# A change to a kernel

A Trainium2 kernel in Tile for eight cores. Each change is traced through the code before it is run; then its result is given, and at the end why.

## The inputs

From the reference program:

~~~python
kernel_name = 'mk_xattn_ffn_d1_seqx_r2_36c7b2'
~~~

The reference program's inputs, by name, type and shape, before any split over the cores:

~~~text
x: bfloat16 [32, 100, 512]
ctx_1024: bfloat16 [32, 722, 512]
L0_xattn_WQ: bfloat16 [512, 512]
L0_xattn_WK: bfloat16 [512, 512]
L0_xattn_WV: bfloat16 [512, 512]
L0_xattn_Wfc: bfloat16 [512, 512]
L0_xattn_bfc: bfloat16 [512]
L0_ffn_gate_w: bfloat16 [16, 512]
L0_ffn_Wg: bfloat16 [16, 1024, 512]
L0_ffn_Wu: bfloat16 [16, 1024, 512]
L0_ffn_Wd: bfloat16 [16, 512, 1024]
L0_ffn_Ws_g: bfloat16 [1024, 512]
L0_ffn_Ws_u: bfloat16 [1024, 512]
L0_ffn_Ws_d: bfloat16 [512, 1024]
~~~

## The kernel

This version passes the check below.

~~~python
import concourse.bass as bass
import concourse.tile as tile
from concourse import mybir
from concourse.masks import make_identity
from concourse.replica_groups import get_cc_xor_peer_info
BF = mybir.dt.bfloat16
F32 = mybir.dt.float32
ALU = mybir.AluOpType
ACT = mybir.ActivationFunctionType
AX = mybir.AxisListType.X
P = 128
NB = 4
T = 100
D = 512
DC = D // P
H = 16
DK = 32
E = 16
EL = 2
F = 1024
FC = F // P
CAP = 12
NT = NB * T
R = 8
SL = NB * CAP
NEG = -1e30
GROUP = [list(range(8))]
SEGS = [(0, 0, 0, 12, 0), (1, 0, 12, 4, 0), (1, 1, 0, 8, 4), (2, 1, 8, 8, 0), (2, 2, 0, 4, 8), (3, 2, 4, 12, 0)]
BLOCKS = {0: [0], 1: [0, 1], 2: [1, 2], 3: [2]}
def input_shard_spec():
    ax = ("core_a", "core_b", "hbm")
    return {
        "x": (ax, None, None),
        "ctx_1024": (ax, None, None),
        "L0_ffn_Wg": (ax, None, None),
        "L0_ffn_Wu": (ax, None, None),
        "L0_ffn_Wd": (ax, None, None),
    }
def kernel(tc, ins, outs):
    nc = tc.nc
    out = outs[0]
    x, ctx = ins["x"], ins["ctx_1024"]
    from contextlib import ExitStack
    es = ExitStack()
    with es:
        cp = es.enter_context(tc.tile_pool(name="const", bufs=1))
        wp = es.enter_context(tc.tile_pool(name="wts", bufs=1))
        ap = es.enter_context(tc.tile_pool(name="acts", bufs=1))
        sp = es.enter_context(tc.tile_pool(name="small", bufs=4))
        tp = es.enter_context(tc.tile_pool(name="tmp", bufs=3))
        att = ExitStack()
        aw = att.enter_context(tc.tile_pool(name="att", bufs=1))
        at = att.enter_context(tc.tile_pool(name="attmp", bufs=2))
        pp = es.enter_context(tc.tile_pool(name="ps", bufs=3, space=bass.MemoryType.PSUM))
        def ps(tag, shape, dt=F32):
            return pp.tile(shape, dt, name="ps_" + tag, tag=tag, bufs={"s": 2, "t": 2, "m": 2, "d": 2}[tag])
        xt = aw.tile([T, NB, D], BF, name="xt")
        ct = aw.tile([T, NB, D], BF, name="ct")
        bfc = cp.tile([T, D], BF, name="bfc")
        gw = cp.tile([E, D], BF, name="gw")
        nc.sync.dma_start(out=ct[:], in_=ctx[:, 0:T, :].rearrange("b t d -> t b d"))
        nc.scalar.dma_start(out=xt[:], in_=x[:, :, :].rearrange("b t d -> t b d"))
        def wload(name, src, rows, cols, wp=wp):
            t = wp.tile([P, cols // P, rows], BF, name=name)
            nc.sync.dma_start_transpose(out=t[:], in_=src)
            return t
        wk = wload("wk", ins["L0_xattn_WK"][:, :], D, D, aw)
        wq = wload("wq", ins["L0_xattn_WQ"][:, :], D, D, aw)
        wv = wload("wv", ins["L0_xattn_WV"][:, :], D, D, aw)
        nc.scalar.dma_start(out=bfc[:], in_=ins["L0_xattn_bfc"][:].unsqueeze(0).to_broadcast([T, D]))
        nc.scalar.dma_start(out=gw[:], in_=ins["L0_ffn_gate_w"][:, :])
        wfc = wload("wfc", ins["L0_xattn_Wfc"][:, :], D, D, aw)
        wsg = wload("wsg", ins["L0_ffn_Ws_g"][:, :], F, D)
        wsu = wload("wsu", ins["L0_ffn_Ws_u"][:, :], F, D)
        wsd = wload("wsd", ins["L0_ffn_Ws_d"][:, :], D, F)
        wg, wu, wd = [], [], []
        for e in range(EL):
            wg.append(wload("wg%d" % e, ins["L0_ffn_Wg"][e, :, :], F, D))
            wu.append(wload("wu%d" % e, ins["L0_ffn_Wu"][e, :, :], F, D))
        for e in range(EL):
            wd.append(wload("wd%d" % e, ins["L0_ffn_Wd"][e, :, :], D, F))
        zero = cp.tile([P, D], BF, name="zero")
        nc.vector.memset(zero[:].bitcast(F32), 0.0)
        ident = cp.tile([P, P], BF, name="ident")
        make_identity(nc, ident[:])
        mask = cp.tile([T, 4, T], BF, name="mask")
        nc.gpsimd.memset(mask[:], 0.0)
        nc.gpsimd.affine_select(out=mask[:], in_=mask[:], compare_op=ALU.is_ge, fill=NEG, base=0,
                                pattern=[[0, 4], [-1, T]], channel_multiplier=1)
        nhalf = cp.tile([T, NB], F32, name="nhalf")
        nc.vector.memset(nhalf[:], -0.5)
        onesP = cp.tile([P, T], F32, name="onesP")
        nc.vector.memset(onesP[:], 1.0)
        def stats(src, mv):
            st = sp.tile([T, 6], F32, name="st")
            nc.vector.bn_stats(st[:], src)
            nc.vector.bn_aggr(mv, st[:])
        def rstd_of(var, n):
            r = sp.tile([T, n], F32, name="rstd%d" % n)
            nc.vector.tensor_scalar(r[:], var, 1e-5, None, op0=ALU.add)
            nc.gpsimd.tensor_tensor(r[:], r[:], nhalf[:, :n], op=ALU.pow)
            return r
        man = ExitStack()
        man.enter_context(tc.manual_schedule(engines={mybir.EngineType.PE, mybir.EngineType.DVE, mybir.EngineType.Activation,
                                             mybir.EngineType.Pool}))
        kz = aw.tile([P, DC, 4, NT], BF, name="kz")
        for o in range(DC):
            (nc.vector if o < 2 else nc.gpsimd).memset(kz[:, o, :, :].bitcast(F32), 0.0)
        va = aw.tile([T, NB, H, DK + 1], BF, name="va")
        nc.gpsimd.memset(va[:, :, :, DK:DK + 1], 1.0)
        identf = cp.tile([P, P], F32, name="identf")
        make_identity(nc, identf[:])
        kT = aw.tile([P, DC, NT], BF, name="kT")
        qT = aw.tile([P, DC, NT], BF, name="qT")
        xT = aw.tile([P, DC, NT], BF, name="xT")
        cT = aw.tile([P, DC, NT], BF, name="cT")
        def warm(n, tag="s"):
            pz = ps(tag, [P, D])
            for _ in range(n):
                nc.tensor.matmul(pz[:], zero[:, 0:P], zero[:], start=True, stop=True)
        warm(7)
        for b in range(NB):
            pc = ps("t", [P, DC, T], BF)
            for c in range(DC):
                nc.tensor.transpose(pc[:, c, :], ct[:, b, c * P:(c + 1) * P], ident[:T, :T])
            nc.scalar.copy(cT[:, :, b * T:(b + 1) * T], pc[:])
        warm(2)
        mv1 = cp.tile([T, NB, 2], F32, name="mv1")
        rs1 = []
        def kz_copy(o):
            for i in range(4):
                s = slice(32 * i, 32 * i + 32)
                nc.vector.tensor_copy(kz[s, o, i, :], kT[s, o, :])
        def stats1(g):
            for b in (2 * g, 2 * g + 1):
                stats(xt[:, b, :], mv1[:, b, :])
            rs1.append(rstd_of(mv1[:, 2 * g:2 * g + 2, 1], 2))
        def norm1(b):
            xn = at.tile([T, D], BF, name="xn", bufs=4)
            nc.vector.tensor_scalar(xn[:], xt[:, b, :], mv1[:, b, 0:1], rs1[b // 2][:, b % 2:b % 2 + 1],
                                    op0=ALU.subtract, op1=ALU.mult)
            return xn
        def tr1(b, xn):
            px = ps("t", [P, DC, T], BF)
            for c in range(DC):
                nc.tensor.transpose(px[:, c, :], xn[:, c * P:(c + 1) * P], ident[:T, :T])
            nc.vector.tensor_copy(xT[:, :, b * T:(b + 1) * T], px[:])
        def st_v(b):
            pv = ps("d", [T, D])
            for c in range(DC):
                nc.tensor.matmul(pv[:], cT[:, c, b * T:(b + 1) * T], wv[:, c, :], start=c == 0, stop=c == DC - 1)
            nc.scalar.copy(va[:, b, :, 0:DK], pv[:].rearrange("p (h k) -> p h k", k=DK))
        stats1(0)
        stats1(1)
        for o in range(DC):
            pk = ps("m", [P, NT])
            for c in range(DC):
                nc.tensor.matmul(pk[:], wk[:, c, o * P:(o + 1) * P], cT[:, c, :], start=c == 0, stop=c == DC - 1)
            nc.scalar.copy(kT[:, o, :], pk[:])
        xn = [norm1(b) for b in range(NB)]
        for b in range(NB):
            tr1(b, xn[b])
        for o in range(DC):
            kz_copy(o)
        for o in range(DC):
            pq = ps("m", [P, NT])
            for c in range(DC):
                nc.tensor.matmul(pq[:], wq[:, c, o * P:(o + 1) * P], xT[:, c, :], start=c == 0, stop=c == DC - 1)
            nc.scalar.mul(qT[:, o, :], pq[:], DK ** -0.5)
        x1 = ap.tile([T, NB, D], F32, name="x1")
        for b in range(NB):
            nc.gpsimd.tensor_tensor(x1[:, b, :], xt[:, b, :], bfc[:], op=ALU.add)
        gwT = cp.tile([P, DC, E], F32, name="gwT")
        gsum = cp.tile([T, E], F32, name="gsum")
        ones = cp.tile([NB * E, T], F32, name="ones")
        nc.gpsimd.memset(ones[:], 1.0)
        jv = cp.tile([T, CAP], F32, name="jv")
        nc.gpsimd.iota(jv[:], pattern=[[1, CAP]], base=1, channel_multiplier=0, allow_small_or_imprecise_dtypes=True)
        wmat = ap.tile([T, NB, 2, EL, R, 16], BF, name="wmat")
        nc.gpsimd.memset(wmat[:].rearrange("p b k e r i -> p (b k e r i)").bitcast(F32), 0.0)
        hh = ap.tile([T, NB, D], BF, name="hh")
        hT = ap.tile([P, DC, NT], BF, name="hT")
        lg = ap.tile([T, NB, E], F32, name="lg")
        pex, pTs, yns, yTs, zs, rsb = {}, {}, {}, {}, {}, {}
        def st_a(b, o):
            bs = slice(b * T, (b + 1) * T)
            if o == 0:
                pex[b] = at.tile([T, H, T], BF, name="pex")
            s_ps = ps("s", [T, 4, T])
            nc.tensor.matmul(s_ps[:], ident[:T, :T], mask[:], start=True, stop=False)
            nc.tensor.matmul(s_ps[:], qT[:, o, bs], kz[:, o, :, bs], start=False, stop=True)
            nm = sp.tile([T, 4], F32, name="nm")
            nc.vector.tensor_reduce(nm[:], s_ps[:], axis=AX, op=ALU.max, negate=True)
            for i in range(4):
                nc.scalar.activation(pex[b][:, 4 * o + i, :], s_ps[:, i, :], ACT.Exp, bias=nm[:, i:i + 1])
        def st_b(b, g):
            if g == 0:
                pTs[b] = at.tile([T, H, T], BF, name="pT")
            pt = ps("t", [T, 8, T], BF)
            for h in range(8):
                nc.tensor.transpose(pt[:, h, :], pex[b][:, 8 * g + h, :], ident[:T, :T])
            nc.vector.tensor_copy(pTs[b][:, 8 * g:8 * g + 8, :], pt[:])
        def st_c(b, g):
            if g == 0:
                yns[b] = at.tile([T, H, DK], BF, name="yn")
            py = ps("m", [T, 8, DK + 1])
            for h in range(8):
                nc.tensor.matmul(py[:, h, :], pTs[b][:, 8 * g + h, :], va[:, b, 8 * g + h, :], start=True, stop=True)
            ri = sp.tile([T, 8], F32, name="ri")
            nc.vector.reciprocal(ri[:], py[:, :, DK])
            nc.vector.tensor_tensor(yns[b][:, 8 * g:8 * g + 8, :], py[:, :, 0:DK],
                                    ri[:].unsqueeze(2).to_broadcast([T, 8, DK]), op=ALU.mult)
        def st_d0(b):
            pyT = ps("d", [P, DC, T], BF)
            ynf = yns[b][:].rearrange("p h k -> p (h k)")
            for c in range(DC):
                nc.tensor.transpose(pyT[:, c, :], ynf[:, c * P:(c + 1) * P], ident[:T, :T])
            yTs[b] = at.tile([P, DC, T], BF, name="yT")
            nc.scalar.copy(yTs[b][:], pyT[:])
        def st_fc(b):
            pf = ps("d", [T, D])
            for c in range(DC):
                nc.tensor.matmul(pf[:], yTs[b][:, c, :], wfc[:, c, :], start=c == 0, stop=c == DC - 1)
            rsb[b] = pf
        def st_x1(b):
            nc.vector.tensor_tensor(x1[:, b, :], rsb[b][:], x1[:, b, :], op=ALU.add)
        def st_stat(b):
            mv = sp.tile([T, 2], F32, name="mv")
            stats(x1[:, b, :], mv[:])
            r = rstd_of(mv[:, 1:2], 1)
            rsb[b] = mv, r
        def st_ln(b):
            mv, r = rsb[b]
            nb = sp.tile([T, 1], F32, name="nb")
            nc.vector.scalar_tensor_tensor(nb[:], mv[:, 0:1], -1.0, r[:], op0=ALU.mult, op1=ALU.mult)
            nc.scalar.activation(hh[:, b, :], x1[:, b, :], ACT.Identity, bias=nb[:], scale=r[:])
            rsb[b] = r, nb
        def st_x1T(b):
            pxT = ps("d" if b < 1 else "s" if b < 3 else "t", [P, DC, T])
            for c in range(DC):
                nc.tensor.transpose(pxT[:, c, :], x1[:, b, c * P:(c + 1) * P], identf[:T, :T])
            zs[b] = at.tile([P, DC, T], F32, name="x1T", bufs=4)
            nc.scalar.copy(zs[b][:], pxT[:])
        def st_lg(b):
            pgl = ps("t", [T, E])
            for c in range(DC):
                nc.tensor.matmul(pgl[:], zs[b][:, c, :], gwT[:, c, :], start=c == 0, stop=c == DC - 1)
            r, nb = rsb[b]
            gm = sp.tile([T, E], F32, name="gm")
            nc.vector.tensor_scalar(gm[:], gsum[:], nb[:], None, op0=ALU.mult)
            nc.vector.scalar_tensor_tensor(lg[:, b, :], pgl[:], r[:], gm[:], op0=ALU.mult, op1=ALU.add)
        def st_hT(b):
            ph = ps("t", [P, DC, T], BF)
            for c in range(DC):
                nc.tensor.transpose(ph[:, c, :], hh[:, b, c * P:(c + 1) * P], ident[:T, :T])
            nc.scalar.copy(hT[:, :, b * T:(b + 1) * T], ph[:])
        def st_g():
            pg = ps("t", [P, DC, E], BF)
            for c in range(DC):
                nc.tensor.transpose(pg[:, c, :], gw[:, c * P:(c + 1) * P], ident[:E, :E])
            nc.vector.tensor_copy(gwT[:], pg[:])
            pg = ps("m", [T, E])
            for c in range(DC):
                nc.tensor.matmul(pg[:], onesP[:], gwT[:, c, :], start=c == 0, stop=c == DC - 1)
            nc.vector.tensor_copy(gsum[:], pg[:])
        hs = ap.tile([P, FC, NT], BF, name="hs")
        todo = [(pair, f) for pair in range(2) for f in range(FC)]
        pend_a, pend_d = [], []
        def up_pe(n):
            for _ in range(min(n, len(todo))):
                pair, f = todo.pop(0)
                ts = slice(pair * 2 * T, pair * 2 * T + 2 * T)
                fs = slice(f * P, (f + 1) * P)
                gu = ps("sm"[len(todo) % 2], [P, 2, 2 * T])
                for i, w in enumerate((wsg, wsu)):
                    for c in range(DC):
                        nc.tensor.matmul(gu[:, i, :], w[:, c, fs], hT[:, c, ts], start=c == 0, stop=c == DC - 1)
                pend_a.append((hs[:, f, ts], gu))
        def up_act(n):
            for _ in range(min(n, len(pend_a))):
                dst, gu = pend_a.pop(0)
                ga = tp.tile([P, 2 * T], BF, name="gs", bufs=6)
                nc.scalar.activation(ga[:], gu[:, 0, :], ACT.Gelu)
                pend_d.append((dst, ga, gu))
        def up_dve(n):
            for _ in range(min(n, len(pend_d))):
                dst, ga, gu = pend_d.pop(0)
                nc.vector.tensor_tensor(dst, ga[:], gu[:, 1, :], op=ALU.mult)
        def up(n):
            for _ in range(n):
                up_pe(1)
                up_act(1)
                up_dve(1)
        NU = 2 * NB
        def s_step(k):
            st_a(k // 2, 2 * (k % 2))
            st_a(k // 2, 2 * (k % 2) + 1)
        for k in range(NU - 1):
            s_step(k)
            if k < NB:
                st_v(k)
            if k == 0:
                st_g()
            b, odd = divmod(k, 2)
            if k >= 5 and odd:
                st_x1(b - 2)
            if k >= 2:
                st_c((k - 2) // 2, odd)
            if k >= 1:
                st_b((k - 1) // 2, (k - 1) % 2)
            if k >= 5 and odd:
                st_x1T(b - 2)
            if k >= 4 and not odd:
                st_fc(b - 2)
            if k >= 6 and not odd:
                st_stat(b - 3)
            if k >= 3 and odd:
                st_d0(b - 1)
        s_step(7)
        st_c(2, 1)
        st_b(3, 0)
        warm(3, "d")
        st_d0(2)
        st_c(3, 0)
        st_ln(0)
        st_b(3, 1)
        st_x1(1)
        st_fc(2)
        st_c(3, 1)
        st_x1T(1)
        st_hT(0)
        st_x1(2)
        st_d0(3)
        st_stat(1)
        st_x1T(2)
        st_stat(2)
        st_ln(1)
        st_fc(3)
        warm(2, "d")
        st_lg(0)
        st_hT(1)
        st_x1(3)
        st_stat(3)
        st_ln(2)
        up_pe(1)
        st_x1T(3)
        st_lg(1)
        up_pe(1)
        st_lg(2)
        st_hT(2)
        up_pe(1)
        st_ln(3)
        st_lg(3)
        up_pe(1)
        m = sp.tile([T, NB], F32, name="m")
        nc.vector.tensor_reduce(m[:], lg[:], axis=AX, op=ALU.max)
        nc.vector.tensor_tensor(lg[:], lg[:], m[:].unsqueeze(2).to_broadcast([T, NB, E]), op=ALU.subtract)
        ex = ap.tile([T, NB, E], F32, name="ex")
        nc.scalar.activation(ex[:], lg[:], ACT.Exp)
        st_hT(3)
        up_act(4)
        sm = sp.tile([T, NB], F32, name="sm")
        nc.vector.tensor_reduce(sm[:], ex[:], axis=AX, op=ALU.add)
        rs = sp.tile([T, NB], F32, name="rs")
        nc.vector.reciprocal(rs[:], sm[:])
        sc = ap.tile([T, NB, E], F32, name="sc")
        nc.vector.tensor_tensor(sc[:], ex[:], rs[:].unsqueeze(2).to_broadcast([T, NB, E]), op=ALU.mult)
        NE = NB * E
        pst = ps("d", [NE, T])
        nc.tensor.transpose(pst[:], sc[:].rearrange("p b e -> p (b e)"), identf[:T, :T])
        scT = ap.tile([NE, T], F32, name="scT")
        nc.vector.tensor_copy(scT[:], pst[:])
        m8a = sp.tile([NE, 8], F32, name="m8a")
        nc.vector.max(m8a[:], scT[:])
        sc2 = ap.tile([NE, T], F32, name="sc2")
        nc.vector.match_replace(sc2[:], m8a[:], scT[:], -1.0)
        up_dve(2)
        up_pe(2)
        up_act(2)
        m8b = sp.tile([NE, 8], F32, name="m8b")
        nc.vector.max(m8b[:], sc2[:])
        maskT = ap.tile([NE, T], F32, name="maskT")
        nc.vector.tensor_scalar(maskT[:], scT[:], m8b[:, 3:4], None, op0=ALU.is_ge)
        up_dve(1)
        posT = ap.tile([NE, T], F32, name="posT")
        nc.vector.tensor_tensor_scan(posT[:], ones[:], maskT[:], 0.0, op0=ALU.mult, op1=ALU.add)
        mposT = ap.tile([NE, T], BF, name="mposT")
        nc.vector.tensor_tensor(mposT[:], posT[:], maskT[:], op=ALU.mult)
        pmp = ps("d", [T, NE], BF)
        nc.tensor.transpose(pmp[:], mposT[:], ident[:NE, :NE])
        up_dve(2)
        up_pe(3)
        up_act(2)
        oh = ap.tile([T, NB, E, CAP], BF, name="oh")
        snd = ap.tile([P, R, EL, DC, NB, CAP], BF, name="snd")
        rcv = ap.tile([P, R, EL, DC, SL], BF, name="rcv")
        for b in range(NB):
            if b == 2:
                up_dve(1)
            nc.vector.tensor_tensor(oh[:, b, :, :], pmp[:, b * E:(b + 1) * E].unsqueeze(2).to_broadcast([T, E, CAP]),
                                    jv[:].unsqueeze(1).to_broadcast([T, E, CAP]), op=ALU.is_equal)
        for b in range(NB):
            for c2 in range(2):
                pd = ps("td"[c2], [P, 2, E * CAP])
                for c in range(2):
                    cc_ = 2 * c2 + c
                    nc.tensor.matmul(pd[:, c, :], hh[:, b, cc_ * P:(cc_ + 1) * P],
                                     oh[:, b, :, :].rearrange("p e j -> p (e j)"), start=True, stop=True)
                dst = snd[:, :, :, 2 * c2:2 * c2 + 2, b, :].rearrange("p s e c j -> p c (s e) j")
                src = pd[:].rearrange("p c (s j) -> p c s j", j=CAP)
                if c2:
                    nc.scalar.copy(dst, src)
                else:
                    nc.vector.tensor_copy(dst, src)
            up_dve(1)
            up_pe(1)
            up_act(1)
        att.close()
        fp = es.enter_context(tc.tile_pool(name="ffn", bufs=1))
        flat = rcv[:].rearrange("p r e c s -> p r (e c s)")
        with tc.collective(replica_groups=GROUP, shared_outs=[flat], sems=1) as cc:
            (sem0,) = cc.sems
            cc.remote_dma_broadcast_einops(flat, snd[:].rearrange("p r e c b j -> p r (e c b j)"),
                                           remote_sem=sem0, rearrange="R p S f -> S p R f")
            man.close()
            cc.wait_inc(sem0, 16, acquire=[rcv[:]])
        eos = [fp.tile([P, EL, D], BF, name="eos%d" % k) for k in range(3)]
        eor = [fp.tile([P, EL, D], BF, name="eor%d" % k) for k in range(3)]
        fin = [fp.tile([T, D], BF, name="fin%d" % b) for b in range(NB)]
        gat = [fp.tile([T, R, D], BF, name="gat%d" % b) for b in range(NB)]
        shared = [t[:] for t in eor] + [t[:] for t in gat]
        with tc.collective(replica_groups=GROUP, shared_outs=shared, sems=7) as cc:
            sem = list(cc.sems)
            wT = ap.tile([P, EL, 6, T], BF, name="wT")
            blk = {}
            n = 0
            for b in range(NB):
                for kk, k in enumerate(BLOCKS[b]):
                    blk[(b, k)] = n
                    n += 1
            for (b, k, i0, ni, j0) in SEGS:
                kk = BLOCKS[b].index(k)
                for e in range(EL):
                    nc.gpsimd.tensor_tensor(
                        wmat[:, b, kk, e, :, i0:i0 + ni],
                        oh[:, b, :, j0:j0 + ni].rearrange("p (r e) j -> p e r j", e=EL)[:, e, :, :],
                        sc[:, b, :].rearrange("p (r e) -> p e r", e=EL)[:, e, :].unsqueeze(2).to_broadcast([T, R, ni]),
                        op=ALU.mult)
            def ffn_up(wgt, wut, rhs_of, n, hdst, split):
                for f in range(FC):
                    fs = slice(f * P, (f + 1) * P)
                    g_ps, u_ps = ps("s", [P, n]), ps("m", [P, n])
                    for c in range(DC):
                        nc.tensor.matmul(g_ps[:], wgt[:, c, fs], rhs_of(c), start=c == 0, stop=c == DC - 1)
                    for c in range(DC):
                        nc.tensor.matmul(u_ps[:], wut[:, c, fs], rhs_of(c), start=c == 0, stop=c == DC - 1)
                    ga = tp.tile([P, NT], BF, name="ga")
                    nc.scalar.activation(ga[:, :n], g_ps[:], ACT.Gelu)
                    if split:
                        nc.vector.tensor_tensor(
                            hdst[:, f, :, :, :].rearrange("p k r i -> p r k i"),
                            ga[:, :n].rearrange("p (r k i) -> p r k i", r=R, k=3),
                            u_ps[:].rearrange("p (r k i) -> p r k i", r=R, k=3), op=ALU.mult)
                    else:
                        nc.vector.tensor_tensor(hdst[:, f, :], ga[:, :n], u_ps[:], op=ALU.mult)
            up_act(4)
            up_dve(4)
            up(2 * FC)
            for e in range(EL):
                pw = ps("t", [P, 6, T], BF)
                for (b, k), n in blk.items():
                    kk = BLOCKS[b].index(k)
                    nc.tensor.transpose(pw[:, n, :], wmat[:, b, kk, e, :, :].rearrange("p r i -> p (r i)"), ident[:T, :T])
                nc.vector.tensor_copy(wT[:, e, :, :], pw[:])
            def shared_down(b, po, stop):
                for f in range(FC):
                    nc.tensor.matmul(po[:], hs[:, f, b * T:(b + 1) * T], wsd[:, f, :], start=f == 0, stop=stop and f == FC - 1)
            for b in range(2):
                po = ps("t", [T, D])
                shared_down(b, po, True)
                nc.vector.tensor_tensor(x1[:, b, :], po[:], x1[:, b, :], op=ALU.add)
            he = [fp.tile([P, FC, 3, R, 16], BF, name="he%d" % e) for e in range(EL)]
            for e in range(EL):
                ffn_up(wg[e], wu[e], lambda c: rcv[:, :, e, c, :], R * SL, he[e], True)
            def expert_down(k):
                for e in range(EL):
                    pe2 = ps("t", [P, D])
                    for f in range(FC):
                        nc.tensor.matmul(pe2[:], he[e][:, f, k, :, :].rearrange("p r i -> p (r i)"), wd[e][:, f, :],
                                         start=f == 0, stop=f == FC - 1)
                    if e:
                        nc.scalar.copy(eos[k][:, e, :], pe2[:])
                    else:
                        nc.vector.tensor_copy(eos[k][:, e, :], pe2[:])
                cc.remote_dma_broadcast_einops(
                    eor[k][:].rearrange("p e d -> p (e d)"), eos[k][:].rearrange("p e d -> p (e d)"),
                    remote_sem=sem[k], rearrange="R (S p) f -> S (R p) f")
                cc.wait_inc(sem[k], 16, acquire=[eor[k][:]])
            ov = out.rearrange("(r b) t d -> b t r d", b=NB)
            pos = {}
            def combine(b):
                if b < 2:
                    pos[b] = ps("m", [T, D])
                last = (BLOCKS[b][-1], EL - 1)
                first = (BLOCKS[b][0], 0)
                for k in BLOCKS[b]:
                    for e in range(EL):
                        nc.tensor.matmul(pos[b][:], wT[:, e, blk[(b, k)], :], eor[k][:, e, :],
                                         start=b < 2 and (k, e) == first, stop=(k, e) == last)
                nc.vector.tensor_tensor(fin[b][:], pos[b][:], x1[:, b, :], op=ALU.add)
                peers = [get_cc_xor_peer_info(r, xor_bit=r) for r in range(1, R)]
                total = sum(bin(p.peer_dma_mask).count("1") for p in peers)
                for arm in tc.SwitchCoreId([mybir.EngineType.Pool, mybir.EngineType.SP], n=128):
                    r = arm.logical % R
                    if r:
                        peer = get_cc_xor_peer_info(arm.logical, xor_bit=r)
                        cc.remote_dma(gat[b][:, r, :], fin[b][:], remote_sem=sem[3 + b], pid=peer.peer_pid,
                                      routing_id=peer.peer_routing_id, dma_engine_mask=peer.peer_dma_mask)
                    else:
                        nc.sync.dma_start(out=ov[b][:, 0, :], in_=fin[b][:])
                        cc.wait_inc(sem[3 + b], total, acquire=[gat[b][:]])
                        nc.sync.dma_start(out=ov[b][:, 1:R, :], in_=gat[b][:, 1:R, :])
            expert_down(0)
            expert_down(1)
            combine(0)
            expert_down(2)
            combine(1)
            for b in (2, 3):
                pos[b] = ps("s", [T, D])
                shared_down(b, pos[b], False)
                combine(b)
~~~

## The check

Each version is built for the chip and then run in the instruction-level simulator with its race detector on. The run must end, and the outputs must be finite and agree with the reference within bounds. A version can fail by a data race, a semaphore race, a deadlock, NaN or inf, wrong values, a read of memory that it has not written, or a refusal by the build. The simulator fills memory that was never written with NaN and refuses most reads of bytes that still belong to an earlier tile. Tile gives a tile its slot at its first write; tiles of one tag take their slots in the order in which the code first writes them, while other ready work may be reordered; a deadlock over slots is found when the kernel is built. The race detector takes semaphore waits and drains, with what follows from them, as order. Queue order serves between TensorE's matmuls and transposes, except in the row-tile case below; on another engine it does not order a compute instruction's write after an earlier compute instruction's read, whatever the distance. It also counts as data races, when nothing orders them, two engines on one PSUM bank and 32-partition quadrant, reads included; two matmuls from different row tiles of one tiling mode into one bank and quadrant; and two Pool instructions in which different Q7 cores both read or both write the same 16 partitions, the cores being counted from each operand's start partition. A wait on an engine's compute instruction covers its earlier compute instructions. Most reads of SBUF or PSUM bytes last written under another tensor's name are refused, padding included.

## Change 1, to the kernel above

~~~diff
--- before.py
+++ after.py
@@ -58,8 +58,8 @@
         ct = aw.tile([T, NB, D], BF, name="ct")
         bfc = cp.tile([T, D], BF, name="bfc")
         gw = cp.tile([E, D], BF, name="gw")
-        nc.sync.dma_start(out=ct[:], in_=ctx[:, 0:T, :].rearrange("b t d -> t b d"))
-        nc.scalar.dma_start(out=xt[:], in_=x[:, :, :].rearrange("b t d -> t b d"))
+        nc.sync.dma_start(out=xt[:], in_=x[:, :, :].rearrange("b t d -> t b d"))
+        nc.scalar.dma_start(out=ct[:], in_=ctx[:, 0:T, :].rearrange("b t d -> t b d"))
         def wload(name, src, rows, cols, wp=wp):
             t = wp.tile([P, cols // P, rows], BF, name=name)
             nc.sync.dma_start_transpose(out=t[:], in_=src)
@@ -95,11 +95,9 @@
             st = sp.tile([T, 6], F32, name="st")
             nc.vector.bn_stats(st[:], src)
             nc.vector.bn_aggr(mv, st[:])
-        def rstd_of(var, n):
-            r = sp.tile([T, n], F32, name="rstd%d" % n)
-            nc.vector.tensor_scalar(r[:], var, 1e-5, None, op0=ALU.add)
-            nc.gpsimd.tensor_tensor(r[:], r[:], nhalf[:, :n], op=ALU.pow)
-            return r
+        def rstd_of(var, r, n):
+            nc.gpsimd.tensor_scalar(r, var, 1e-5, None, op0=ALU.add)
+            nc.gpsimd.tensor_tensor(r, r, nhalf[:, :n], op=ALU.pow)
         man = ExitStack()
         man.enter_context(tc.manual_schedule(engines={mybir.EngineType.PE, mybir.EngineType.DVE, mybir.EngineType.Activation,
                                              mybir.EngineType.Pool}))
@@ -134,7 +132,9 @@
         def stats1(g):
             for b in (2 * g, 2 * g + 1):
                 stats(xt[:, b, :], mv1[:, b, :])
-            rs1.append(rstd_of(mv1[:, 2 * g:2 * g + 2, 1], 2))
+            r = sp.tile([T, 2], F32, name="rstd2")
+            rstd_of(mv1[:, 2 * g:2 * g + 2, 1], r[:], 2)
+            rs1.append(r)
         def norm1(b):
             xn = at.tile([T, D], BF, name="xn", bufs=4)
             nc.vector.tensor_scalar(xn[:], xt[:, b, :], mv1[:, b, 0:1], rs1[b // 2][:, b % 2:b % 2 + 1],
@@ -224,17 +224,13 @@
             rsb[b] = pf
         def st_x1(b):
             nc.vector.tensor_tensor(x1[:, b, :], rsb[b][:], x1[:, b, :], op=ALU.add)
+        mv2 = cp.tile([T, NB, 2], F32, name="mv2")
+        r2 = cp.tile([T, NB], F32, name="r2")
         def st_stat(b):
-            mv = sp.tile([T, 2], F32, name="mv")
-            stats(x1[:, b, :], mv[:])
-            r = rstd_of(mv[:, 1:2], 1)
-            rsb[b] = mv, r
-        def st_ln(b):
-            mv, r = rsb[b]
-            nb = sp.tile([T, 1], F32, name="nb")
-            nc.vector.scalar_tensor_tensor(nb[:], mv[:, 0:1], -1.0, r[:], op0=ALU.mult, op1=ALU.mult)
-            nc.scalar.activation(hh[:, b, :], x1[:, b, :], ACT.Identity, bias=nb[:], scale=r[:])
-            rsb[b] = r, nb
+            stats(x1[:, b, :], mv2[:, b, :])
+            rstd_of(mv2[:, b, 1:2], r2[:, b:b + 1], 1)
+            nc.gpsimd.tensor_scalar(hh[:, b, :], x1[:, b, :], mv2[:, b, 0:1], r2[:, b:b + 1],
+                                    op0=ALU.subtract, op1=ALU.mult)
         def st_x1T(b):
             pxT = ps("d" if b < 1 else "s" if b < 3 else "t", [P, DC, T])
             for c in range(DC):
@@ -242,13 +238,12 @@
             zs[b] = at.tile([P, DC, T], F32, name="x1T", bufs=4)
             nc.scalar.copy(zs[b][:], pxT[:])
         def st_lg(b):
-            pgl = ps("t", [T, E])
+            pgl = ps("d", [T, E])
             for c in range(DC):
                 nc.tensor.matmul(pgl[:], zs[b][:, c, :], gwT[:, c, :], start=c == 0, stop=c == DC - 1)
-            r, nb = rsb[b]
-            gm = sp.tile([T, E], F32, name="gm")
-            nc.vector.tensor_scalar(gm[:], gsum[:], nb[:], None, op0=ALU.mult)
-            nc.vector.scalar_tensor_tensor(lg[:, b, :], pgl[:], r[:], gm[:], op0=ALU.mult, op1=ALU.add)
+            rsb[b] = pgl
+        def st_lgd(b):
+            nc.vector.scalar_tensor_tensor(lg[:, b, :], gsum[:], mv2[:, b, 0:1], rsb[b][:], op0=ALU.mult, op1=ALU.subtract)
         def st_hT(b):
             ph = ps("t", [P, DC, T], BF)
             for c in range(DC):
@@ -264,31 +259,41 @@
                 nc.tensor.matmul(pg[:], onesP[:], gwT[:, c, :], start=c == 0, stop=c == DC - 1)
             nc.vector.tensor_copy(gsum[:], pg[:])
         hs = ap.tile([P, FC, NT], BF, name="hs")
-        todo = [(pair, f) for pair in range(2) for f in range(FC)]
-        pend_a, pend_d = [], []
+        todo = [(pair, f, i) for pair in range(2) for f in range(FC) for i in range(2)]
+        pend_a, pend_d, cur = [], [], {}
         def up_pe(n):
             for _ in range(min(n, len(todo))):
-                pair, f = todo.pop(0)
+                pair, f, i = todo.pop(0)
                 ts = slice(pair * 2 * T, pair * 2 * T + 2 * T)
                 fs = slice(f * P, (f + 1) * P)
-                gu = ps("sm"[len(todo) % 2], [P, 2, 2 * T])
-                for i, w in enumerate((wsg, wsu)):
-                    for c in range(DC):
-                        nc.tensor.matmul(gu[:, i, :], w[:, c, fs], hT[:, c, ts], start=c == 0, stop=c == DC - 1)
-                pend_a.append((hs[:, f, ts], gu))
+                if i == 0:
+                    cur[0] = ps("sm"[f % 2], [P, 2, 2 * T])
+                gu = cur[0]
+                w = (wsg, wsu)[i]
+                for c in range(DC):
+                    nc.tensor.matmul(gu[:, i, :], w[:, c, fs], hT[:, c, ts], start=c == 0, stop=c == DC - 1)
+                if i:
+                    pend_a.append((hs[:, f, ts], gu))
         def up_act(n):
             for _ in range(min(n, len(pend_a))):
                 dst, gu = pend_a.pop(0)
-                ga = tp.tile([P, 2 * T], BF, name="gs", bufs=6)
+                ga = tp.tile([P, 2 * T], BF, name="gs", bufs=5)
                 nc.scalar.activation(ga[:], gu[:, 0, :], ACT.Gelu)
                 pend_d.append((dst, ga, gu))
         def up_dve(n):
             for _ in range(min(n, len(pend_d))):
                 dst, ga, gu = pend_d.pop(0)
                 nc.vector.tensor_tensor(dst, ga[:], gu[:, 1, :], op=ALU.mult)
+        def up_pool(n):
+            for _ in range(min(n, len(pend_a))):
+                up_act(1)
+                dst, ga, gu = pend_d.pop(0)
+                ub = tp.tile([P, 2 * T], BF, name="ub", bufs=2)
+                nc.scalar.copy(ub[:], gu[:, 1, :])
+                nc.gpsimd.tensor_tensor(dst, ga[:], ub[:], op=ALU.mult)
         def up(n):
             for _ in range(n):
-                up_pe(1)
+                up_pe(2)
                 up_act(1)
                 up_dve(1)
         NU = 2 * NB
@@ -310,55 +315,48 @@
                 st_b((k - 1) // 2, (k - 1) % 2)
             if k >= 5 and odd:
                 st_x1T(b - 2)
+                st_stat(b - 2)
             if k >= 4 and not odd:
                 st_fc(b - 2)
-            if k >= 6 and not odd:
-                st_stat(b - 3)
             if k >= 3 and odd:
                 st_d0(b - 1)
         s_step(7)
         st_c(2, 1)
         st_b(3, 0)
-        warm(3, "d")
+        st_hT(0)
+        st_lg(0)
+        st_x1(1)
         st_d0(2)
         st_c(3, 0)
-        st_ln(0)
         st_b(3, 1)
-        st_x1(1)
         st_fc(2)
+        st_x1T(1)
+        st_x1(2)
         st_c(3, 1)
-        st_x1T(1)
-        st_hT(0)
-        st_x1(2)
-        st_d0(3)
         st_stat(1)
         st_x1T(2)
         st_stat(2)
-        st_ln(1)
+        st_d0(3)
+        st_lg(1)
         st_fc(3)
-        warm(2, "d")
-        st_lg(0)
-        st_hT(1)
         st_x1(3)
         st_stat(3)
-        st_ln(2)
-        up_pe(1)
+        st_lg(2)
         st_x1T(3)
-        st_lg(1)
-        up_pe(1)
-        st_lg(2)
+        st_hT(1)
         st_hT(2)
-        up_pe(1)
-        st_ln(3)
         st_lg(3)
-        up_pe(1)
+        for b in range(NB):
+            st_lgd(b)
+        nc.vector.tensor_tensor(lg[:], lg[:], r2[:].unsqueeze(2).to_broadcast([T, NB, E]), op=ALU.mult)
         m = sp.tile([T, NB], F32, name="m")
-        nc.vector.tensor_reduce(m[:], lg[:], axis=AX, op=ALU.max)
+        nc.vector.tensor_reduce(m[:], lg[:], axis=AX, op=ALU.min)
         nc.vector.tensor_tensor(lg[:], lg[:], m[:].unsqueeze(2).to_broadcast([T, NB, E]), op=ALU.subtract)
         ex = ap.tile([T, NB, E], F32, name="ex")
-        nc.scalar.activation(ex[:], lg[:], ACT.Exp)
+        nc.scalar.activation(ex[:], lg[:], ACT.Exp, scale=-1.0)
+        up_pe(2)
         st_hT(3)
-        up_act(4)
+        up_pe(3)
         sm = sp.tile([T, NB], F32, name="sm")
         nc.vector.tensor_reduce(sm[:], ex[:], axis=AX, op=ALU.add)
         rs = sp.tile([T, NB], F32, name="rs")
@@ -366,7 +364,7 @@
         sc = ap.tile([T, NB, E], F32, name="sc")
         nc.vector.tensor_tensor(sc[:], ex[:], rs[:].unsqueeze(2).to_broadcast([T, NB, E]), op=ALU.mult)
         NE = NB * E
-        pst = ps("d", [NE, T])
+        pst = ps("t", [NE, T])
         nc.tensor.transpose(pst[:], sc[:].rearrange("p b e -> p (b e)"), identf[:T, :T])
         scT = ap.tile([NE, T], F32, name="scT")
         nc.vector.tensor_copy(scT[:], pst[:])
@@ -374,29 +372,26 @@
         nc.vector.max(m8a[:], scT[:])
         sc2 = ap.tile([NE, T], F32, name="sc2")
         nc.vector.match_replace(sc2[:], m8a[:], scT[:], -1.0)
-        up_dve(2)
+        up_pe(3)
+        up_pool(4)
         up_pe(2)
-        up_act(2)
+        up_pool(1)
         m8b = sp.tile([NE, 8], F32, name="m8b")
         nc.vector.max(m8b[:], sc2[:])
         maskT = ap.tile([NE, T], F32, name="maskT")
         nc.vector.tensor_scalar(maskT[:], scT[:], m8b[:, 3:4], None, op0=ALU.is_ge)
-        up_dve(1)
         posT = ap.tile([NE, T], F32, name="posT")
         nc.vector.tensor_tensor_scan(posT[:], ones[:], maskT[:], 0.0, op0=ALU.mult, op1=ALU.add)
         mposT = ap.tile([NE, T], BF, name="mposT")
         nc.vector.tensor_tensor(mposT[:], posT[:], maskT[:], op=ALU.mult)
-        pmp = ps("d", [T, NE], BF)
+        pmp = ps("t", [T, NE], BF)
         nc.tensor.transpose(pmp[:], mposT[:], ident[:NE, :NE])
-        up_dve(2)
-        up_pe(3)
-        up_act(2)
+        up_pe(2)
+        up_pool(1)
         oh = ap.tile([T, NB, E, CAP], BF, name="oh")
         snd = ap.tile([P, R, EL, DC, NB, CAP], BF, name="snd")
         rcv = ap.tile([P, R, EL, DC, SL], BF, name="rcv")
         for b in range(NB):
-            if b == 2:
-                up_dve(1)
             nc.vector.tensor_tensor(oh[:, b, :, :], pmp[:, b * E:(b + 1) * E].unsqueeze(2).to_broadcast([T, E, CAP]),
                                     jv[:].unsqueeze(1).to_broadcast([T, E, CAP]), op=ALU.is_equal)
         for b in range(NB):
@@ -408,13 +403,12 @@
                                      oh[:, b, :, :].rearrange("p e j -> p (e j)"), start=True, stop=True)
                 dst = snd[:, :, :, 2 * c2:2 * c2 + 2, b, :].rearrange("p s e c j -> p c (s e) j")
                 src = pd[:].rearrange("p c (s j) -> p c s j", j=CAP)
-                if c2:
+                if c2 or b == 3:
                     nc.scalar.copy(dst, src)
                 else:
                     nc.vector.tensor_copy(dst, src)
-            up_dve(1)
             up_pe(1)
-            up_act(1)
+        up_pool(2)
         att.close()
         fp = es.enter_context(tc.tile_pool(name="ffn", bufs=1))
         flat = rcv[:].rearrange("p r e c s -> p r (e c s)")
@@ -426,10 +420,12 @@
             cc.wait_inc(sem0, 16, acquire=[rcv[:]])
         eos = [fp.tile([P, EL, D], BF, name="eos%d" % k) for k in range(3)]
         eor = [fp.tile([P, EL, D], BF, name="eor%d" % k) for k in range(3)]
-        fin = [fp.tile([T, D], BF, name="fin%d" % b) for b in range(NB)]
-        gat = [fp.tile([T, R, D], BF, name="gat%d" % b) for b in range(NB)]
+        fin = [fp.tile([T, D], BF, name="fin%d" % b) for b in range(NB - 1)]
+        fin += [fp.tile([T, D // 2], BF, name="fin3%d" % h) for h in range(2)]
+        gat = [fp.tile([T, R, D], BF, name="gat%d" % b) for b in range(NB - 1)]
+        gat += [fp.tile([T, R, D // 2], BF, name="gat3%d" % h) for h in range(2)]
         shared = [t[:] for t in eor] + [t[:] for t in gat]
-        with tc.collective(replica_groups=GROUP, shared_outs=shared, sems=7) as cc:
+        with tc.collective(replica_groups=GROUP, shared_outs=shared, sems=8) as cc:
             sem = list(cc.sems)
             wT = ap.tile([P, EL, 6, T], BF, name="wT")
             blk = {}
@@ -466,18 +462,20 @@
             up_act(4)
             up_dve(4)
             up(2 * FC)
+            assert not todo and not pend_a and not pend_d
             for e in range(EL):
                 pw = ps("t", [P, 6, T], BF)
                 for (b, k), n in blk.items():
                     kk = BLOCKS[b].index(k)
                     nc.tensor.transpose(pw[:, n, :], wmat[:, b, kk, e, :, :].rearrange("p r i -> p (r i)"), ident[:T, :T])
                 nc.vector.tensor_copy(wT[:, e, :, :], pw[:])
-            def shared_down(b, po, stop):
+            def shared_down(b, po, cols):
                 for f in range(FC):
-                    nc.tensor.matmul(po[:], hs[:, f, b * T:(b + 1) * T], wsd[:, f, :], start=f == 0, stop=stop and f == FC - 1)
+                    nc.tensor.matmul(po[:, cols], hs[:, f, b * T:(b + 1) * T], wsd[:, f, cols], start=f == 0,
+                                     stop=b < 2 and f == FC - 1)
             for b in range(2):
                 po = ps("t", [T, D])
-                shared_down(b, po, True)
+                shared_down(b, po, slice(0, D))
                 nc.vector.tensor_tensor(x1[:, b, :], po[:], x1[:, b, :], op=ALU.add)
             he = [fp.tile([P, FC, 3, R, 16], BF, name="he%d" % e) for e in range(EL)]
             for e in range(EL):
@@ -498,34 +496,39 @@
                 cc.wait_inc(sem[k], 16, acquire=[eor[k][:]])
             ov = out.rearrange("(r b) t d -> b t r d", b=NB)
             pos = {}
-            def combine(b):
+            def combine(b, q, cols):
                 if b < 2:
                     pos[b] = ps("m", [T, D])
                 last = (BLOCKS[b][-1], EL - 1)
                 first = (BLOCKS[b][0], 0)
                 for k in BLOCKS[b]:
                     for e in range(EL):
-                        nc.tensor.matmul(pos[b][:], wT[:, e, blk[(b, k)], :], eor[k][:, e, :],
+                        nc.tensor.matmul(pos[b][:, cols], wT[:, e, blk[(b, k)], :], eor[k][:, e, cols],
                                          start=b < 2 and (k, e) == first, stop=(k, e) == last)
-                nc.vector.tensor_tensor(fin[b][:], pos[b][:], x1[:, b, :], op=ALU.add)
+                nc.vector.tensor_tensor(fin[q][:], pos[b][:, cols], x1[:, b, cols], op=ALU.add)
                 peers = [get_cc_xor_peer_info(r, xor_bit=r) for r in range(1, R)]
                 total = sum(bin(p.peer_dma_mask).count("1") for p in peers)
                 for arm in tc.SwitchCoreId([mybir.EngineType.Pool, mybir.EngineType.SP], n=128):
                     r = arm.logical % R
                     if r:
                         peer = get_cc_xor_peer_info(arm.logical, xor_bit=r)
-                        cc.remote_dma(gat[b][:, r, :], fin[b][:], remote_sem=sem[3 + b], pid=peer.peer_pid,
+                        cc.remote_dma(gat[q][:, r, :], fin[q][:], remote_sem=sem[3 + q], pid=peer.peer_pid,
                                       routing_id=peer.peer_routing_id, dma_engine_mask=peer.peer_dma_mask)
                     else:
-                        nc.sync.dma_start(out=ov[b][:, 0, :], in_=fin[b][:])
-                        cc.wait_inc(sem[3 + b], total, acquire=[gat[b][:]])
-                        nc.sync.dma_start(out=ov[b][:, 1:R, :], in_=gat[b][:, 1:R, :])
+                        nc.sync.dma_start(out=ov[b][:, 0, cols], in_=fin[q][:])
+                        cc.wait_inc(sem[3 + q], total, acquire=[gat[q][:]])
+                        nc.sync.dma_start(out=ov[b][:, 1:R, cols], in_=gat[q][:, 1:R, :])
+            full = slice(0, D)
             expert_down(0)
             expert_down(1)
-            combine(0)
+            combine(0, 0, full)
             expert_down(2)
-            combine(1)
-            for b in (2, 3):
-                pos[b] = ps("s", [T, D])
-                shared_down(b, pos[b], False)
-                combine(b)
+            combine(1, 1, full)
+            pos[2] = ps("s", [T, D])
+            shared_down(2, pos[2], full)
+            combine(2, 2, full)
+            for h in range(2):
+                cols = slice(h * D // 2, (h + 1) * D // 2)
+                pos[3] = ps("s", [T, D])
+                shared_down(3, pos[3], cols)
+                combine(3, 3 + h, cols)
~~~

### Trace

**Step 1. The diff, hunk by hunk.**
- Loads: `xt` moves to the sync queue, `ct` to the scalar queue.
- `rstd_of` now takes `r` and runs the add on Pool, before the Pool `pow`.
- `stats1` makes the `rstd2` tile itself.
- `mv2`, `r2` are new `cp` tiles; `st_stat` also writes `hh` on Pool; `st_ln` goes.
- `st_lg` takes its PSUM tile from tag `d` (was `t`) and stores it in `rsb[b]`; the new `st_lgd` reads it on DVE.
- `todo` holds half units; `up_pool` is new, with tag `ub` (2 slots); `gs` goes from 6 slots to 5.
- The tail after the attention loop is reordered; both `warm(..., "d")` calls go.
- Softmax uses negated logits, `ALU.min`, `scale=-1.0`.
- `pst`, `pmp` move from tag `d` to `t`; batch 3's dispatch copies go to ACT.
- `fin`, `gat` for batch 3 are split into halves, `sems` goes from 7 to 8, and `shared_down`, `combine` take `cols`.

**Step 2. Loads.** Both tiles keep their shape and source. The transposes stay on `nc.sync`, one stream, so the corruption the Trainium skill describes for two transposing streams does not arise. Tile orders readers behind the DMA. Closed.

**Step 3. Statistics on Pool.** `nc.gpsimd.tensor_scalar(r, var, 1e-5, ...)` reads and writes SBUF only, so the Trainium skill's bar on GpSimd in PSUM is not touched. All operands start at partition 0, so each Q7 core keeps its own 16 partitions through add, pow and the `hh` write. The two pointer scalars `mv2[:, b, 0:1]` and `r2[:, b:b + 1]` are both F32. `mv2[:, b, :]` is written by `bn_aggr` and `r2[:, b]` by the add before either is read. `hh` = (x1 − mean)·rstd, the same value as before. Closed by those lines.

**Step 4. Softmax sign.** `st_lgd` gives gsum·mean − pgl, which is minus the centred logit; multiplying by `r2` gives −logit. The min of that is −max(logit), the subtraction gives max − logit, and `Exp` with `scale=-1.0` gives exp(logit − max). `scalar_tensor_tensor` has one PSUM input, `rsb[b]`. The values agree.

**Step 5. Does each `rsb[b]` survive its rebinding?** `st_fc(b)` binds `pf`, `st_x1(b)` reads it, and `st_lg(b)` rebinds it to `pgl`. In the tail, `st_x1(0)` (trip k=5) precedes `st_lg(0)`; `st_x1(1)` precedes `st_lg(1)`; likewise 2 and 3. The Python bindings are right. What remains is how long each `pgl` is held.

**Step 6. Can tag `d` hold the tiles?** `ps` fixes `"d": 2`. Each `pgl` lives until `st_lgd(b)`, and the code writes

`for b in range(NB): st_lgd(b)`

only after `st_lg(3)`. The first writes in tag `d` run as follows, calling the slots A and B.
- k=6: `st_fc(1)` writes `pf1`, say A.
- `st_lg(0)`: `pgl0` takes B, once the copy of `st_d0(1)` frees it. It is held until `st_lgd(0)`.
- `st_x1(1)` reads `pf1`; A frees.
- `st_d0(2)`: `pyT2` in A, freed by its ACT copy.
- `st_fc(2)`: `pf2` in A, freed by `st_x1(2)`.
- `st_d0(3)`: `pyT3` in A, freed by its ACT copy.
- `st_lg(1)`: `pgl1` in A, held until `st_lgd(1)`.
- `st_fc(3)`: `pf3` needs a slot; A holds `pgl1` and B holds `pgl0`.

This assumes the kindest allocation, any free slot. With strict rotation, `st_fc(2)` would already ask for `pgl0`'s slot.

**Step 7. Can either slot free first?** `st_lgd(0)` and `st_lgd(1)` are DVE instructions. In code order on DVE, before them, stand `st_x1(3)`

`nc.vector.tensor_tensor(x1[:, b, :], rsb[b][:], x1[:, b, :], op=ALU.add)`

and the statistics of batch 3. `st_x1(3)` reads `pf3`, which has no slot. So `pf3` waits for `st_lgd`, `st_lgd` stands behind `st_x1(3)` on DVE, and `st_x1(3)` waits for `pf3`. That is a cycle.

Would the scheduler lift `st_lgd(0)` ahead? Its inputs `pgl0`, `gsum` and `mv2[:, 0, 0:1]` are ready, so free reordering could. But `tc.manual_schedule(engines={PE, DVE, Activation, Pool})` is entered before this and closed only at `man.close()`, inside the first collective. Its body is not printed; its name and engine list say that these four engines keep the written order. Under that order the cycle stands. Even past `pf3`, `pgl2` and `pgl3` would make four logit tiles over two slots with no reader between.

Before the change, `st_lg` was followed at once by its DVE readers and the tile was in `t`, so no such hold existed.

**Step 8. The split units.** `todo` has 32 halves. `up_pe(2)`, `(3)`, `(3)` make 8, so f=0..3 in `s,m,s,m`: two per tag, which fits. `up_pool(4)` drains all four; `pend_d` is empty on each entry, since `up_act(1)` adds one and the pop takes it. Then f=4, f=5, and four single halves make f=6 and 7, drained by `up_pool(2)`. Sixteen halves remain; `up(2 * FC)` drains them, so the `assert` holds. `ub` is copied out of PSUM by ACT before Pool reads it. Pair 0 needs `hT` of batches 0 and 1, both written before. Closed.

**Step 9. Tag `t`.** `pmp` holds one slot until the four `oh` writes; the `pd` tiles come after. `pst` frees at the `scT` copy. Nothing is stuck there.

**Step 10. Halves of batch 3.** `q` runs 0..4, so `sem[3 + q]` reaches `sem[7]`, inside 8. Each half has its own `ps("s", [T, D])` tile; `start` on f=0 clears the bits and only `cols` is written and read. `gat[q]` is `[T, R, 256]` against `ov[b][:, 1:R, cols]`: shapes agree. Each half has its own semaphore, `fin` and `gat`. Space: `gs` loses 400 bytes, `ub` adds 800, and the halves sum to the old size. Small.

**Step 11. Weighing.** The only fault found is the hold of `pgl0` and `pgl1` in the two `d` slots while `st_fc(3)` waits. It depends on DVE keeping code order, which `manual_schedule` indicates, and it would be met at build, before any simulated value. The forecast is a deadlock over slots of tag `d`.

Verdict before the run: it deadlocks (chance of passing: 8 in 100).

### Result

The version deadlocked.

~~~text
concourse.bass_interp.DeadlockException: Deadlock detected!
Tile ps_d_824 (needed by I-825, InstMatmult from kernel.py::223) is waiting for a slot of tag 'd' of pool 'ps' (bufs=2); all of that tag's slots are held by ps_d_732, ps_d_819.
If the tiles on a line above must be live at the same time, raise bufs= for their tag or give some of them another tag.
Core 0, ins I-826, InstMatmult from kernel.py::223 deadlocked waiting for instruction I-825, InstMatmult from kernel.py::223 to start in instruction I-826
Core 0, ins I-827, InstMatmult from kernel.py::223 deadlocked waiting for instruction I-826, InstMatmult from kernel.py::223 to start in instruction I-827
Core 0, ins I-829, InstTensorTensor from kernel.py::226 deadlocked waiting for instruction I-828, InstMatmult from kernel.py::223 to complete in instruction I-829
Core 0, ins I-831, InstBNStats from kernel.py::96 deadlocked waiting for instruction I-829, InstTensorTensor from kernel.py::226 to complete in instruction I-831
Core 0, ins I-832, InstBNStatsAggregate from kernel.py::97 deadlocked waiting for instruction I-831, InstBNStats from kernel.py::96 to complete in instruction I-832
Core 0, ins I-833, InstTensorScalarPtr from kernel.py::99 deadlocked waiting for instruction I-832, InstBNStatsAggregate from kernel.py::97 to complete in instruction I-833
Core 0, ins I-834, InstTensorTensor from kernel.py::100 deadlocked waiting for instruction I-833, InstTensorScalarPtr from kernel.py::99 to complete in instruction I-834
Core 0, ins I-835, InstTensorScalarPtr from kernel.py::232 deadlocked waiting for instruction I-834, InstTensorTensor from kernel.py::100 to complete in instruction I-835
Core 0, ins I-835, InstTensorScalarPtr from kernel.py::232 deadlocked waiting for
~~~

## Trying a fix

Steps 6 and 7 found this fault. The message fits: ps_d_824, the tile of `st_fc(3)` for I-825 at line 223, waits while ps_d_732 and ps_d_819, by the count `pgl0` and `pgl1`, hold both slots. I-829 at line 226 is `st_x1(3)`, ahead of `st_lgd`.

~~~diff
--- before.py
+++ after.py
@@ -339,4 +339,5 @@
         st_d0(3)
         st_lg(1)
+        st_lgd(0)
         st_fc(3)
         st_x1(3)
@@ -346,6 +347,7 @@
         st_hT(1)
         st_hT(2)
+        st_lgd(1)
         st_lg(3)
-        for b in range(NB):
+        for b in (2, 3):
             st_lgd(b)
         nc.vector.tensor_tensor(lg[:], lg[:], r2[:].unsqueeze(2).to_broadcast([T, NB, E]), op=ALU.mult)
~~~

`st_lgd(0)` frees a slot of tag d before `st_fc(3)`; `st_x1(3)` frees it for `pgl2`, and `st_lgd(1)` frees the other for `pgl3`. No first write then waits for a reader written after it, and each `st_lgd` follows its own statistics. No tile is added. The remaining risk is a fault the deadlock hid, in the Pool statistics, the split up units or the eight-semaphore collective; none shows in a recount. Chance of passing: 86 in 100.

The patched version passed the check.

The pass confirms that the hold on tag `d` is gone and that the deadlock hid no second fault the check finds; the patched version was not run on a chip. The patch cures the fault. It gives up only the grouping of all four `st_lgd`. The move of `st_lgd(1)` in its second hunk leaves DVE's written order as it was, and no run tested that move alone. Another place to try a mend is the `"d"` in `st_lg`; no run tried that.

## Why change 1 failed

The rule that decides the case is `"d": 2`, which the message repeats as `bufs=2`: a tile of tag `d` needs one of two slots, and each is held until its tile's last reader.

In the first passing kernel `pgl` was in tag `t` and its DVE reader stood inside `st_lg` itself, so each logit tile's last reader was written before the tag's next first write.

On a chip. The build stops while the instructions are being ordered, so no program exists and nothing reaches a chip.

The trace in hindsight. The forecast was right. Steps 6 and 7 decided it. Step 7 rested on the unprinted body of `manual_schedule`, read from its name and engine list; the result agrees, since no `st_lgd` was lifted ahead to free a slot. Step 6 left open whether slots rotate strictly; the stop at `st_fc(3)`, not at `st_fc(2)`, settles that they did not here. Step 7's further remark on `pgl2` and `pgl3` does not show a second cycle: past `st_x1(3)` and batch 3's statistics the next DVE instructions are the `st_lgd` calls, which could free slots while TensorE waits. The failing run never reached that point, and the patched version writes `st_lgd(1)` before `st_lg(3)`, so the pass does not test it.

To carry over. When a change parts a tile's write from its read, or moves the tile to another tag, list that tag's first writes in code order. Where a first write finds every slot held, check that at least one holder's last reader can run without waiting, through the order of its own engine or through another engine, for an instruction that needs the new tile.
